# A change to a kernel

A Trainium2 kernel in raw Bass. Each change is traced through the code before it is run; then its result is given, and at the end why.

## The inputs

From the reference program:

~~~python
kernel_name = 'mk_seq_postln_d1_jaxref_r4_f7f307'
_drawn_inputs = setup_inputs
def setup_inputs(seed: int=0):
    np.random.seed(seed)
    _w = jnp.asarray
    def _L0_attn_setup():
        import jax, jax.numpy as jnp
        import numpy as np
        N_HEAD = 16
        key = jax.random.key(seed)
        k1, k2, k3, k4, k5 = jax.random.split(key, 5)
        B, T, C = (8, 512, 256)
        hs = C // N_HEAD
        return {'ids': jax.random.normal(k1, (B, T, C), dtype=jnp.float32), 'qkv_w': jax.random.normal(k2, (3 * hs, C), dtype=jnp.float32) * C ** (-0.5), 'qkv_b': jax.random.normal(k3, (3 * hs,), dtype=jnp.float32) * 0.02, 'proj_w': jax.random.normal(k4, (C, C), dtype=jnp.float32) * C ** (-0.5), 'proj_b': jax.random.normal(k5, (C,), dtype=jnp.float32) * 0.02}
    _L0_attn_in = _L0_attn_setup()
    def _L0_ffn_setup():
        import jax, jax.numpy as jnp
        import numpy as np
        H_DIM, E_DIM = (256, 128)
        N_SHARED, N_ROUTED, TOP_K = (2, 16, 4)
        B, S = (4, 512)
        key = jax.random.key(seed)
        ks = jax.random.split(key, 6)
        sc = 1.0 / np.sqrt(H_DIM)
        ec = 1.0 / np.sqrt(E_DIM)
        return {'x': jax.random.normal(ks[0], (B, S, H_DIM), dtype=jnp.float32), 'shared_up': jax.random.uniform(ks[1], (N_SHARED, E_DIM, H_DIM), jnp.float32, -sc, sc), 'shared_down': jax.random.uniform(ks[2], (N_SHARED, H_DIM, E_DIM), jnp.float32, -ec, ec), 'routed_up': jax.random.uniform(ks[3], (N_ROUTED, E_DIM, H_DIM), jnp.float32, -sc, sc), 'routed_down': jax.random.uniform(ks[4], (N_ROUTED, H_DIM, E_DIM), jnp.float32, -ec, ec), 'router_w': jax.random.uniform(ks[5], (N_ROUTED, H_DIM), jnp.float32, -sc, sc)}
    _L0_ffn_in = _L0_ffn_setup()
    _d = {'L0_attn_ids': _L0_attn_in['ids'], 'L0_attn_qkv_w': _L0_attn_in['qkv_w'], 'L0_attn_qkv_b': _L0_attn_in['qkv_b'], 'L0_attn_proj_w': _L0_attn_in['proj_w'], 'L0_attn_proj_b': _L0_attn_in['proj_b'], 'L0_ffn_shared_up': _L0_ffn_in['shared_up'], 'L0_ffn_shared_down': _L0_ffn_in['shared_down'], 'L0_ffn_routed_up': _L0_ffn_in['routed_up'], 'L0_ffn_routed_down': _L0_ffn_in['routed_down'], 'L0_ffn_router_w': _L0_ffn_in['router_w']}
    _x0 = _d['L0_attn_ids']
    _d['L0_attn_ids'] = jax.random.normal(jax.random.fold_in(jax.random.key(seed), 1), (4, 2048, 256), dtype=_x0.dtype)
    del _x0
    return _d
def setup_inputs(seed=0):
    import zlib
    import numpy as np
    out = dict(_drawn_inputs(seed))
    spreads = {}
    factors = {'L0_attn_proj_b': 200.0}
    for name, (base, spread) in spreads.items():
        noise = np.random.default_rng([zlib.crc32(name.encode()), seed]).standard_normal(out[name].shape)
        drawn = base * np.exp(spread * noise) if base else spread * noise
        out[name] = jnp.asarray(drawn.astype(out[name].dtype))
    for name, factor in factors.items():
        out[name] = (out[name] * factor).astype(out[name].dtype)
    return out
~~~

## The kernel

This version passes the check below. Parts that the changes do not touch are left out, as marked.

~~~python
from contextlib import ExitStack
import concourse.bass as bass
from concourse import mybir
ALU = mybir.AluOpType
ACT = mybir.ActivationFunctionType
AX = mybir.AxisListType
F32 = mybir.dt.float32
F32R = mybir.dt.float32r
P = 128
B, SEQ, C = 4, 2048, 256
HS = 16
HEADS = C // HS
QD = 32
NQ = P // QD
NSH, NRT, TOPK = 2, 16, 4
NE = NSH + NRT
KH = C // P
T = 512
NCH = T // P
NT = B * SEQ // T
TPB = SEQ // T
LAG = 3
NUP = 3
RING = 6
GRP = 4
NG = NRT // GRP
PAD = 8 - TOPK
WCH = 3
EPS = 1e-5
EULER = 2.718281828459045
def build(nc, x, xt, qkv_wt, qkv_b, proj_wt, proj_b, up_t, down_t, router_t, out):
    ctx = ExitStack()
    with ctx:
        def sb(name, shape, dt=F32):
            return ctx.enter_context(nc.sbuf_tensor(name, shape, dt))
        def bank(name):
            return ctx.enter_context(nc.psum_tensor(name, [P, 512], F32))
        def sem(name):
            return ctx.enter_context(nc.semaphore(name))
# ... lines 40 to 43 left out
        w_heads = stage[:, 4 * WCH * C:4 * WCH * C + HEADS * C].rearrange("d (n f) -> d n f", n=HEADS)
# ... lines 45 to 49 left out
        x1_tok = sb("x1_tok", [P, 2, NCH, C])
# ... lines 51 to 54 left out
        w_qkv = sb("w_qkv", [P, KH, 3 * HS])
        b_qkv = sb("b_qkv", [P, 3 * HS])
        qkv = sb("qkv", [P, 3, NCH, NQ, QD])
        q_t = sb("q_t", [HS + 1, T])
        q_st, k_st = sb("q_st", [P, T], F32R), sb("k_st", [P, T], F32R)
        o_st, w_st = sb("o_st", [P, T], F32R), sb("w_st", [P, C], F32R)
        w_proj = sb("w_proj", [P, C])
        scores = sb("scores", [P, NCH, P])
        causal = sb("causal", [P, P])
        ident = sb("ident", [P, P])
        state = sb("state", [HS, NCH + 1, HS])
        state_rep = sb("state_rep", [HS + 1, NCH, NQ, QD])
        keep = sb("keep", [HS, 2])
        rt_st = sb("rt_st", [P, KH, P], F32R)
        lg_t = sb("lg_t", [P, T])
        logits = sb("logits", [P, NCH, NRT])
        euler = sb("euler", [P, NCH * NRT])
        mhalf = sb("mhalf", [P, NCH])
# ... lines 73 to 75 left out
        probs = sb("probs", [P, NCH, NRT + PAD])
        top8 = sb("top8", [P, NCH, 8])
        chosen = sb("chosen", [P, NCH, 8])
        unchosen = sb("unchosen", [P, NCH, NRT + PAD])
        gate_tok = sb("gate_tok", [P, NCH, NRT])
        bearer = sb("bearer", [P, 1])
        gate_t = sb("gate_t", [NRT, T])
        gate_dram = nc.dram_tensor("gate_dram", [NRT, T], F32).ap()
        acc = [bank(f"acc{h}") for h in range(KH)]
        up_ps = [bank(f"up_ps{i}") for i in range(NUP)]
        m0, m1, m2 = (bank(f"m{i}") for i in range(3))
        xt_in, x_in, small_in, heads_in = sem("xt_in"), sem("x_in"), sem("small_in"), sem("heads_in")
        w_in = [sem(f"w_in{c}") for c in range(NE // WCH)]
        gate_out = sem("gate_out")
        gate_in = [sem(f"gate_in{g}") for g in range(NG)]
        out_dma = sem("out_dma")
        CONSTS = 16
        consts, w_hi_done, w_lo_done = sem("consts"), sem("w_hi_done"), sem("w_lo_done")
        wsum_done = sem("wsum_done")
        up_done = sem("up_done")
        down_done = sem("down_done")
        acc0_done = sem("acc0_done")
# ... lines 98 to 101 left out
        gelu_done = sem("gelu_done")
        hi_done = sem("hi_done")
        qhi_done, khi_done, ohi_done = sem("qhi_done"), sem("khi_done"), sem("ohi_done")
        acc0_out, gatet_done, lgt_done = sem("acc0_out"), sem("gatet_done"), sem("lgt_done")
        x1hi_done = sem("x1hi_done")
        gated = sem("gated")
        lo_done = sem("lo_done")
        qkv_done = sem("qkv_done")
        qk_split, o_split = sem("qk_split"), sem("o_split")
        masked, acc1_out, rep_done = sem("masked"), sem("acc1_out"), sem("rep_done")
        kept = sem("kept")
        state_done = sem("state_done")
        x1lo_done = sem("x1lo_done")
        logits_done, lmax_done, shift_done, lsum_done, linv_done = sem("logits_done"), sem("lmax_done"), sem("shift_done"), sem("lsum_done"), sem("linv_done")
# ... lines 116 to 137 left out
        ln1, ln2 = Norm("ln1"), Norm("ln2")
# ... lines 139 to 141 left out
        tokens = [slice(c * P, (c + 1) * P) for c in range(NCH)]
        halves = tokens
        def wait(eng, s, count):
            if not isinstance(count, int) or count > 0:
                eng.wait_ge(s, count)
        def two_halves(ps):
            return ps[:, :].rearrange("p (c f) -> p c f", c=2)
        block = ctx.enter_context(nc.Block())
        @block.sync
        def _(sp):
            sp.dma_start(x_t[:, :, :], xt[0]).then_inc(xt_in, 16)
            sp.dma_start(w_qkv[:, :, :], qkv_wt).then_inc(small_in, 16)
            sp.dma_start(b_qkv[:, :], qkv_b.partition_broadcast(P)).then_inc(small_in, 16)
            sp.wait_ge(consts, 1)
            for k in range(NQ):
                sp.dma_start(w_heads[k * QD:k * QD + HS], proj_wt).then_inc(heads_in, 16)
                sp.dma_start(w_heads[k * QD + HS:k * QD + HS + 1, 0, :], proj_b.rearrange("(a f) -> a f", a=1))\
                    .then_inc(heads_in, 16)
            sp.dma_start(w_rout, router_t).then_inc(out_dma, 16)
            sp.dma_start(x_tok[:, :, :], x_v[0]).then_inc(x_in, 16)
            n = WCH * C
            for c in range(NE // WCH):
                if c >= 2:
                    sp.wait_ge(w_lo_done, 3 + 2 * (c - 1))
                at = (c % 2) * 2 * n
                es = slice(c * WCH, (c + 1) * WCH)
# ... lines 168 to 206 left out
            store(NT - 1)
            sp.wait_ge(out_dma, 16 * (NT + 1))
        @block.gpsimd
        def _(pool):
            pool.memset(w_heads, 0.0).then_inc(consts, 1)
            for buf, value in ((ident[:, :], 0.0), (causal[:, :], 1.0), (euler[:, :], EULER), (mhalf[:, :], -0.5),
                               (probs[:, :, :], -1.0), (chosen[:, :, :], -1.0), (keep[:, :], 0.0),
                               (state[:, :, :], 0.0), (qkv[:, :, :, :, :], 0.0), (state_rep[:, :, :, :], 0.0)):
                pool.memset(buf, value).then_inc(consts, 1)
            pool.memset(rt_st[:, :, :].bitcast(mybir.dt.uint32), 0).then_inc(consts, 1)
            pool.wait_ge(consts, 12)
            pool.memset(qkv[:, 0, :, :, HS:HS + 1], 1.0).then_inc(consts, 1)
            pool.affine_select(out=ident[:, :], in_=ident[:, :], compare_op=ALU.not_equal, fill=1.0,
                               base=0, pattern=[[-1, P]], channel_multiplier=1).then_inc(consts, 1)
            pool.affine_select(out=causal[:, :], in_=causal[:, :], compare_op=ALU.is_ge, fill=0.0,
                               base=0, pattern=[[1, P]], channel_multiplier=-1).then_inc(consts, 1)
            ones_at = state_rep[:, :, :, :].rearrange("p c k j -> p (c k) j")
            pool.affine_select(out=ones_at, in_=ones_at, compare_op=ALU.not_equal, fill=1.0,
                               base=-HS * (2 * QD + 1), pattern=[[0, NCH * NQ], [1, QD]],
                               channel_multiplier=2 * QD).then_inc(consts, 1)
            def rstd(ln, n):
                wait(pool, ln.var_done, n + 1)
                pool.tensor_tensor(ln.rstd[:, :], ln.var[:, :], mhalf[:, :], ALU.pow).then_inc(ln.rstd_done, 1)
            def exps(p):
                wait(pool, shift_done, p + 1)
                pool.tensor_tensor(expd[:, :, :].rearrange("p c e -> p (c e)"), euler[:, :],
                                   shifted[:, :, :].rearrange("p c e -> p (c e)"), ALU.pow).then_inc(exp_done, 1)
# ... lines 234 to 243 left out
        def _(act):
            def front_qk(p):
                wait(act, qkt_ps, p + 1)
                act.activation(q_st[:, :], m1[:, :], ACT.Copy).then_inc(qhi_done, 1)
                act.activation(k_st[:, :], m2[:, :], ACT.Copy).then_inc(khi_done, 1)
            def front_o(p):
                wait(act, ot_ps, p + 1)
                act.activation(o_st[:, :], m1[:, :], ACT.Copy).then_inc(ohi_done, 1)
            def front_lgt(p):
                wait(act, lgt_ps, p + 1)
                act.activation(lg_t[:, :], m1[:, :], ACT.Copy).then_inc(lgt_done, 1)
            def front_x1(p, par):
                wait(act, x1t_ps, p + 1)
                for h, ps in enumerate((m0, m2)):
                    act.activation(x1t_hi[:, par, h, :], ps[:, :], ACT.Copy).then_inc(x1hi_done, 1)
            def front_gate(p):
                wait(act, gatet_ps, p + 1)
                wait(act, gate_out, 16 * p)
                act.activation(gate_t[:, :], m1[0:NRT, :], ACT.Copy).then_inc(gatet_done, 1)
            def back_acc(q):
                wait(act, acc0_done, q + 1)
                act.activation(y_t[:, 0, :], acc[0][:, :], ACT.Copy).then_inc(acc0_out, 1)
            def high(t, u):
                g = NE * t + u
                if u < NSH:
                    wait(act, gelu_done, g + 1)
                else:
                    wait(act, gated, NRT * t + u - NSH + 1)
                wait(act, down_done, g + 1 - RING)
                act.activation(h_hi[:, u % RING, :], h_gelu[:, u % NUP, :], ACT.Copy).then_inc(hi_done, 1)
            def tile(t, par, first=False, last=False):
                for u in range(NE):
                    if u > 0:
                        high(t, u - 1)
                    elif not first:
                        high(t - 1, NE - 1)
                    wait(act, up_done, NE * t + u + 1)
                    if not (first and u < NUP):
                        wait(act, lo_done, NE * t + u + 1 - NUP)
                    act.activation(h_gelu[:, u % NUP, :], up_ps[u % NUP][:, :], ACT.Gelu).then_inc(gelu_done, 1)
                    if u == LAG - 1 and not first:
                        back_acc(t - 1)
                    if not last:
                        if u == 1:
                            front_qk(t + 1)
                        if u == 4:
                            front_o(t + 1)
                        if u == 8:
                            front_x1(t + 1, 1 - par)
                        if u == 9:
                            front_lgt(t + 1)
                        if u == 16:
                            front_gate(t + 1)
            act.wait_ge(out_dma, 16)
            act.wait_ge(consts, CONSTS)
            act.activation(rt_st[:, :, 0:NRT], w_rout, ACT.Copy).then_inc(w_hi_done, 1)
            front_qk(0)
            n = WCH * C
            def split(c):
                act.wait_ge(w_in[c], 32)
                at = (c % 2) * 2 * n
                es = slice(c * WCH, (c + 1) * WCH)
                act.activation(up_hi[:, es].rearrange("p r k e -> p (r k e)"), stage[:, at:at + n], ACT.Copy)\
                    .then_inc(w_hi_done, 1)
                act.activation(dn_hi[:, es].rearrange("p r f -> p (r f)"), stage[:, at + n:at + 2 * n], ACT.Copy)\
                    .then_inc(w_hi_done, 1)
            act.wait_ge(wsum_done, 1)
            act.activation(w_st[:, :], w_proj[:, :], ACT.Copy).then_inc(w_hi_done, 1)
            front_o(0)
            for c in range(2):
                split(c)
            front_x1(0, 0)
            front_lgt(0)
            for c in range(2, NE // WCH):
                split(c)
            front_gate(0)
            tile(0, 0, first=True)
            with act.Fori(1, NT - 1, 2) as i:
                tile(i, 1)
# ... lines 323 to 327 left out
        def _(pe):
            def front_qkv(p):
                wait(pe, xt_in, 16 * (p + 1))
                for c in range(NCH):
                    for h in range(KH):
                        mm = pe.matmul(m0[:, c * 3 * HS:(c + 1) * 3 * HS], x_t[:, h, tokens[c]], w_qkv[:, h, :],
                                       start=h == 0, stop=h == KH - 1)
                mm.then_inc(qkv_ps, 1)
            def front_qkt(p):
                wait(pe, qkv_done, 3 * (p + 1))
                wait(pe, gatet_done, p)
                for c in range(NCH):
                    pe.transpose(m1[:, tokens[c]], qkv[:, 0, c].rearrange("p k j -> p (k j)"), ident[:, :])
                    mm = pe.transpose(m2[:, tokens[c]], qkv[:, 1, c].rearrange("p k j -> p (k j)"), ident[:, :])
                mm.then_inc(qkt_ps, 1)
            def front_ds(p):
                for c in range(NCH):
                    mm = pe.matmul(m0[0:HS, c * HS:(c + 1) * HS], qkv[:, 1, c, 0, 0:HS], qkv[:, 2, c, 0, 0:HS],
                                   start=True, stop=True)
                mm.then_inc(ds_ps, 1)
            def front_scores(p):
                wait(pe, qk_split, 4 * (p + 1))
                for c in range(NCH):
                    mm = pe.matmul(m1[:, tokens[c]], k_st[:, tokens[c]], q_st[:, tokens[c]], start=True, stop=True)
                mm.then_inc(scores_ps, 1)
            def front_out(p):
                wait(pe, masked, p + 1)
                wait(pe, rep_done, p + 1)
                for c in range(NCH):
                    pe.matmul(m1[:, tokens[c]], qkv[:, 2, c].rearrange("p k j -> p (k j)"), scores[:, c, :],
                              start=True, stop=False)
                    mm = pe.matmul(m1[:, tokens[c]], state_rep[:, c].rearrange("p k j -> p (k j)"), q_t[:, tokens[c]],
                                   start=False, stop=True)
                mm.then_inc(ot_ps, 1)
            def front_proj(p):
                wait(pe, o_split, p + 1)
                wait(pe, ln2.summed, 2 * (p - 1))
                for c in range(NCH):
                    mm = pe.matmul(two_halves((m0, m2)[c // 2])[:, c % 2, :], o_st[:, tokens[c]], w_st[:, :],
                                   start=True, stop=True)
                mm.then_inc(proj_ps, 1)
            def front_x1t(p, par):
                wait(pe, ln1.done, NCH * (p + 1))
                for h in range(KH):
                    for c in range(NCH):
                        mm = pe.transpose((m0, m2)[h][:, tokens[c]], x1_tok[:, par, c, halves[h]], ident[:, :])
                mm.then_inc(x1t_ps, 1)
            def front_lgt(p, par):
                wait(pe, x1lo_done, KH * (p + 1))
                for h in range(KH):
                    for n, b in enumerate((x1t_hi, x1t_lo)):
                        mm = pe.matmul(m1[:, :], rt_st[:, h, :], b[:, par, h, :], start=h + n == 0, stop=h + n == KH)
                mm.then_inc(lgt_ps, 1)
            def front_logits(p):
                wait(pe, lgt_done, p + 1)
                for c in range(NCH):
                    mm = pe.transpose(m1[:, tokens[c]], lg_t[:, tokens[c]], ident[:, :])
                mm.then_inc(logits_ps, 1)
            def front_gatet(p):
                wait(pe, gate_done, p + 1)
                for c in range(NCH):
                    mm = pe.transpose(m1[0:NRT, tokens[c]], gate_tok[:, c, :], ident[:, :])
                mm.then_inc(gatet_ps, 1)
            def back(q, last=False):
                wait(pe, acc0_out, q + 1)
                wait(pe, acc1_out, q + 1)
                if last:
                    pe.wait_ge(ln2.summed, 2 * q)
                for c in range(NCH):
                    for h in range(KH):
                        mm = pe.transpose(two_halves((m0, m2)[c // 2])[:, c % 2, halves[h]], y_t[:, h, tokens[c]],
                                          ident[:, :])
                mm.then_inc(back_ps, 1)
            def up(t, u, par):
                if u == 0:
# ... lines 403 to 410 left out
            def down(t, u):
                wait(pe, lo_done, NE * t + u + 1)
                if u == 0:
                    wait(pe, acc0_out, t)
                    wait(pe, acc1_out, t)
                for h in range(KH):
                    for n, (a, b) in enumerate(((dn_hi, h_hi), (dn_hi, h_lo), (dn_lo, h_hi))):
                        mm = pe.matmul(acc[h][:, :], a[:, u, halves[h]], b[:, u % RING, :],
                                       start=u == 0 and n == 0, stop=u == NE - 1 and n == 2)
                    if u == NE - 1 and h == 0:
                        mm.then_inc(acc0_done, 1)
                mm.then_inc(down_done, 1)
            def tile(t, par, first=False, last=False):
                for u in range(NE):
                    if first and u % WCH == 0:
                        pe.wait_ge(w_lo_done, 3 + 2 * (u // WCH + 1))
                    if not (first and u < NUP):
                        wait(pe, gelu_done, NE * t + u + 1 - NUP)
                    up(t, u, par)
                    p = t + 1
                    if not last:
                        if u == 0:
                            front_qkv(p)
                        if u == 1:
                            front_qkt(p)
                        if u == 2:
                            front_ds(p)
                        if u == 3:
                            front_scores(p)
                    if u == 3 and not first:
                        if not last:
                            wait(pe, state_done, (NCH + 1) * (p + 1))
                        back(t - 1)
                    if not last:
                        if u == 4:
                            front_out(p)
                        if u == 5:
                            front_proj(p)
                        if u == 8:
                            front_x1t(p, 1 - par)
                        if u == 9:
                            front_lgt(p, 1 - par)
                        if u == 10:
                            front_logits(p)
                        if u == 16:
                            front_gatet(p)
                    if u >= LAG:
                        down(t, u - LAG)
                    elif not first:
                        down(t - 1, NE + u - LAG)
            pe.wait_ge(small_in, 32)
            pe.wait_ge(consts, CONSTS)
            front_qkv(0)
            front_qkt(0)
            front_ds(0)
            front_scores(0)
            front_out(0)
            pe.wait_ge(w_lo_done, 3)
            front_proj(0)
            front_x1t(0, 0)
            front_lgt(0, 0)
            front_logits(0)
            front_gatet(0)
            tile(0, 0, first=True)
            with pe.Fori(1, NT - 1, 2) as i:
                tile(i, 1)
# ... lines 477 to 482 left out
        def _(dve):
            def norm(ln, n, ps, res):
                for i in range(2):
                    dve.tensor_tensor(pre_ln[:, 2 * i:2 * i + 2, :], two_halves(ps[i]), res[:, 2 * i:2 * i + 2, :],
# ... lines 487 to 505 left out
            def normalise(ln, n, dst):
                wait(dve, ln.rstd_done, n + 1)
                dve.scalar_tensor_tensor(out=ln.shift[:, :], in0=ln.sums[:, :, 0], scalar=-0.5, in1=ln.rstd[:, :],
                                         op0=ALU.mult, op1=ALU.mult).then_inc(ln.shift_done, 1)
                wait(dve, ln.shift_done, n + 1)
                for c in range(NCH):
                    dve.tensor_scalar(dst[:, c, :], pre_ln[:, c, :], ln.rstd[:, c:c + 1], ln.shift[:, c:c + 1],
                                      ALU.mult, ALU.add).then_inc(ln.done, 1)
            def front_qkv(p):
                wait(dve, qkv_ps, p + 1)
                ps = m0[:, 0:NCH * 3 * HS].rearrange("p (c f) -> p c f", c=NCH)
                for i in range(3):
                    part = slice(i * HS, (i + 1) * HS)
                    dve.tensor_tensor(qkv[:, i, :, :, 0:HS],
                                      ps[:, :, part].unsqueeze(2).to_broadcast([P, NCH, NQ, HS]),
                                      b_qkv[:, part].unsqueeze(1).unsqueeze(1).to_broadcast([P, NCH, NQ, HS]),
                                      ALU.add).then_inc(qkv_done, 1)
            def front_qk(p):
                wait(dve, qhi_done, p + 1)
                dve.tensor_copy(q_t[:, :], m1[0:HS + 1, :]).then_inc(qk_split, 1)
                lo_part(q_st, m1, 2 * QD, P).then_inc(qk_split, 1)
                wait(dve, khi_done, p + 1)
                lo_part(k_st, m2, QD, 2 * QD).then_inc(qk_split, 1)
                lo_part(k_st, m2, 3 * QD, P).then_inc(qk_split, 1)
            def lo_part(st, src, a, b):
                return dve.tensor_tensor(st[a:b, :], src[a:b, :], st[a:b, :].bitcast(F32), ALU.subtract)
            def front_o(p):
                wait(dve, ohi_done, p + 1)
                lo_part(o_st, m1, 2 * QD, P).then_inc(o_split, 1)
            def front_state(p, even):
                wait(dve, ds_ps, p + 1)
                wait(dve, state_done, (NCH + 1) * p)
                wait(dve, kept, p)
                wait(dve, ot_ps, p)
                if even:
                    dve.tensor_scalar(state[:, 0, :], state[:, NCH, :], keep[:, 0:1], None, ALU.mult)\
                        .then_inc(state_done, 1)
                else:
                    dve.tensor_copy(state[:, 0, :], state[:, NCH, :]).then_inc(state_done, 1)
                for c in range(NCH):
                    wait(dve, state_done, (NCH + 1) * p + c + 1)
                    dve.tensor_tensor(state[:, c + 1, :], m0[0:HS, c * HS:(c + 1) * HS], state[:, c, :], ALU.add)\
                        .then_inc(state_done, 1)
                wait(dve, state_done, (NCH + 1) * (p + 1))
                dve.tensor_copy(state_rep[0:HS, :, :, 0:HS],
                                state[:, 0:NCH, :].unsqueeze(2).to_broadcast([HS, NCH, NQ, HS])).then_inc(rep_done, 1)
                if even:
                    dve.tensor_scalar(keep[:, 1:2], keep[:, 0:1], -1.0, 1.0, ALU.mult, ALU.add).then_inc(kept, 1)
                else:
                    dve.tensor_copy(keep[:, 0:1], keep[:, 1:2]).then_inc(kept, 1)
            def front_mask(p):
                wait(dve, scores_ps, p + 1)
                dve.tensor_tensor(scores[:, :, :], m1[:, :].rearrange("p (c t) -> p c t", c=NCH),
                                  causal[:, :].unsqueeze(1).to_broadcast([P, NCH, P]), ALU.mult).then_inc(masked, 1)
            def front_norm(p):
                wait(dve, proj_ps, p + 1)
                wait(dve, x_in, 16 * (p + 1))
                wait(dve, ln2.done, NCH * (p - 1))
                norm(ln1, p, (m0, m2), x_tok)
            def front_x1lo(p, par):
                for h, ps in enumerate((m0, m2)):
                    wait(dve, x1hi_done, KH * p + h + 1)
                    dve.tensor_tensor(x1t_lo[:, par, h, :], ps[:, :], x1t_hi[:, par, h, :].bitcast(F32), ALU.subtract)\
                        .then_inc(x1lo_done, 1)
            def router_shift(p):
                wait(dve, logits_ps, p + 1)
                ps = m1[:, :].rearrange("p (c k j) -> p c j k", c=NCH, k=NQ)
                dve.tensor_reduce(logits[:, :, :], ps[:, :, 0:NRT, 0:2], AX.X, ALU.add).then_inc(logits_done, 1)
                wait(dve, logits_done, p + 1)
                dve.tensor_reduce(lmax[:, :], logits[:, :, :], AX.X, ALU.max).then_inc(lmax_done, 1)
                wait(dve, lmax_done, p + 1)
                dve.tensor_tensor(shifted[:, :, :], logits[:, :, :],
                                  lmax[:, :].unsqueeze(2).to_broadcast([P, NCH, NRT]), ALU.subtract)\
                    .then_inc(shift_done, 1)
            def router_gate(p):
                wait(dve, exp_done, p + 1)
                dve.tensor_reduce(lsum[:, :], expd[:, :, :], AX.X, ALU.add).then_inc(lsum_done, 1)
                wait(dve, lsum_done, p + 1)
                dve.reciprocal(linv[:, :], lsum[:, :]).then_inc(linv_done, 1)
                wait(dve, linv_done, p + 1)
                dve.tensor_tensor(probs[:, :, 0:NRT], expd[:, :, :],
                                  linv[:, :].unsqueeze(2).to_broadcast([P, NCH, NRT]), ALU.mult).then_inc(probs_done, 1)
                wait(dve, probs_done, p + 1)
                dve.memset(bearer[:, :], 0.0)
                for c in range(NCH):
                    dve.max(top8[:, c, :], probs[:, c, 0:NRT]).then_inc(top_done, 1)
                wait(dve, top_done, NCH * (p + 1))
                dve.tensor_copy(chosen[:, :, 0:TOPK], top8[:, :, 0:TOPK]).then_inc(chosen_done, 1)
                wait(dve, chosen_done, p + 1)
                dve.memset(bearer[:, :], 0.0)
                for c in range(NCH):
                    dve.match_replace(unchosen[:, c, :], chosen[:, c, :], probs[:, c, :], 0.0).then_inc(repl_done, 1)
                wait(dve, repl_done, NCH * (p + 1))
                dve.tensor_tensor(gate_tok[:, :, :], probs[:, :, 0:NRT], unchosen[:, :, 0:NRT], ALU.subtract)\
                    .then_inc(gate_done, 1)
            def back_acc(q):
                wait(dve, down_done, NE * (q + 1))
                dve.tensor_copy(y_t[:, 1, :], acc[1][:, :]).then_inc(acc1_out, 1)
            def back_norm(q, par, last=False):
                wait(dve, back_ps, q + 1)
                wait(dve, ln1.done, NCH * (q + 2) if not last else NCH * NT)
                norm(ln2, q, (m0, m2), x1_tok[:, par])
            def back_out(q):
                wait(dve, out_dma, 16 * (q + 1))
                normalise(ln2, q, out_tok)
            def low(t, u):
                wait(dve, hi_done, NE * t + u + 1)
                dve.tensor_tensor(h_lo[:, u % RING, :], h_gelu[:, u % NUP, :], h_hi[:, u % RING, :].bitcast(F32),
                                       ALU.subtract).then_inc(lo_done, 1)
            def tile(t, par, first=False, last=False):
                for u in range(NE):
                    if u > 0:
                        low(t, u - 1)
                    elif not first:
                        low(t - 1, NE - 1)
                    if u >= NSH:
                        r = u - NSH
                        if r % GRP == 0:
                            wait(dve, gate_in[r // GRP], 16 * (t + 1))
                        wait(dve, gelu_done, NE * t + u + 1)
                        dve.tensor_tensor(h_gelu[:, u % NUP, :], h_gelu[:, u % NUP, :], gates[:, r, :], ALU.mult)\
                            .then_inc(gated, 1)
                    p = t + 1
                    if not last:
                        if u == 0:
                            front_qkv(p)
                        if u == 1:
                            front_qk(p)
                        if u == 2:
                            front_state(p, even=par == 1)
                        if u == 3:
                            front_mask(p)
                    if not first:
                        if u == 2:
                            back_acc(t - 1)
                        if u == 3:
                            back_norm(t - 1, 1 - par, last)
                        if u == 4:
                            if not last:
                                front_o(p)
                            back_out(t - 1)
                    elif u == 4:
                        front_o(p)
                    if not last:
                        if u == 5:
                            front_norm(p)
                        if u == 6:
                            normalise(ln1, p, x1_tok[:, 1 - par])
                        if u == 8:
                            front_x1lo(p, 1 - par)
                        if u == 10:
                            router_shift(p)
                        if u == 15:
                            router_gate(p)
            n = WCH * C
            def split(c):
                at = (c % 2) * 2 * n
                es = slice(c * WCH, (c + 1) * WCH)
                for k, (hi, lo, axes) in enumerate(((up_hi, up_lo, "p r k e -> p (r k e)"),
                                                    (dn_hi, dn_lo, "p r f -> p (r f)"))):
                    dve.wait_ge(w_hi_done, 2 + 2 * c + k + 1)
                    dve.tensor_tensor(lo[:, es].rearrange(axes), stage[:, at + k * n:at + (k + 1) * n],
                                      hi[:, es].rearrange(axes).bitcast(F32), ALU.subtract).then_inc(w_lo_done, 1)
            dve.wait_ge(small_in, 32)
            dve.wait_ge(consts, CONSTS)
            front_qkv(0)
            dve.wait_ge(w_hi_done, 1)
            dve.tensor_tensor(rt_st[:, :, QD:QD + NRT], w_rout, rt_st[:, :, 0:NRT].bitcast(F32), ALU.subtract)\
                .then_inc(w_lo_done, 1)
            front_qk(0)
            front_state(0, even=True)
            front_mask(0)
            dve.wait_ge(heads_in, 2 * 16 * NQ)
            dve.tensor_reduce(w_proj[:, :], w_heads.rearrange("d n f -> d f n"), AX.X, ALU.add).then_inc(wsum_done, 1)
            dve.wait_ge(w_hi_done, 2)
            lo_part(w_st, w_proj, QD, 2 * QD).then_inc(w_lo_done, 1)
            lo_part(w_st, w_proj, 3 * QD, P).then_inc(w_lo_done, 1)
            front_o(0)
            split(0)
            front_norm(0)
            split(1)
            normalise(ln1, 0, x1_tok[:, 0])
            front_x1lo(0, 0)
            split(2)
            router_shift(0)
            split(3)
            router_gate(0)
            for c in range(4, NE // WCH):
                split(c)
            tile(0, 0, first=True)
            with dve.Fori(1, NT - 1, 2) as i:
# ... lines 697 to 703 left out
def kernel(L0_attn_ids, L0_attn_qkv_w, L0_attn_qkv_b, L0_attn_proj_w, L0_attn_proj_b, L0_ffn_shared_up,
# ... lines 705 to 726 left out
    args = [nc.dram_tensor(name, a.shape, F32, kind="ExternalInput").ap() for name, a in arrays.items()]
    out = nc.dram_tensor("out", (B * SEQ, C), F32, kind="ExternalOutput").ap()
# ... lines 729 to 732 left out
~~~

## The check

Each version is built for the chip and then run in the instruction-level simulator with its race detector on. The run must end, and the outputs must be finite and agree with the reference within bounds. A version can fail by a data race, a semaphore race, a deadlock, NaN or inf, wrong values, a read of memory that it has not written, or a refusal by the build. The simulator fills memory that was never written with NaN and refuses most reads of bytes that still belong to an earlier tile. The race detector takes semaphore waits and drains, with what follows from them, as order. Queue order serves between TensorE's matmuls and transposes, except in the row-tile case below; on another engine it does not order a compute instruction's write after an earlier compute instruction's read, whatever the distance. It also counts as data races, when nothing orders them, two engines on one PSUM bank and 32-partition quadrant, reads included; two matmuls from different row tiles of one tiling mode into one bank and quadrant; and two Pool instructions in which different Q7 cores both read or both write the same 16 partitions, the cores being counted from each operand's start partition. A wait on an engine's compute instruction covers its earlier compute instructions. Most reads of SBUF or PSUM bytes last written under another tensor's name are refused, padding included.

## Change 1, to the kernel above

~~~diff
--- before.py
+++ after.py
@@ -55,7 +55,6 @@
         w_qkv = sb("w_qkv", [P, KH, 3 * HS])
         b_qkv = sb("b_qkv", [P, 3 * HS])
         qkv = sb("qkv", [P, 3, NCH, NQ, QD])
-        q_t = sb("q_t", [HS + 1, T])
         q_st, k_st = sb("q_st", [P, T], F32R), sb("k_st", [P, T], F32R)
         o_st, w_st = sb("o_st", [P, T], F32R), sb("w_st", [P, C], F32R)
         w_proj = sb("w_proj", [P, C])
@@ -63,7 +62,8 @@
         causal = sb("causal", [P, P])
         ident = sb("ident", [P, P])
         state = sb("state", [HS, NCH + 1, HS])
-        state_rep = sb("state_rep", [HS + 1, NCH, NQ, QD])
+        s_st = sb("s_st", [P, NCH, NQ, QD], F32R)
+        one_st = sb("one_st", [P, NCH, NQ, QD])
         keep = sb("keep", [HS, 2])
         rt_st = sb("rt_st", [P, KH, P], F32R)
         lg_t = sb("lg_t", [P, T])
@@ -89,9 +89,9 @@
         gate_out = sem("gate_out")
         gate_in = [sem(f"gate_in{g}") for g in range(NG)]
         out_dma = sem("out_dma")
-        CONSTS = 16
+        CONSTS, FIRST_CONSTS = 16, 4
         consts, w_hi_done, w_lo_done = sem("consts"), sem("w_hi_done"), sem("w_lo_done")
-        wsum_done = sem("wsum_done")
+        heads_clear, wsum_done = sem("heads_clear"), sem("wsum_done")
         up_done = sem("up_done")
         down_done = sem("down_done")
         acc0_done = sem("acc0_done")
@@ -102,13 +102,14 @@
         gelu_done = sem("gelu_done")
         hi_done = sem("hi_done")
         qhi_done, khi_done, ohi_done = sem("qhi_done"), sem("khi_done"), sem("ohi_done")
+        shi_done = sem("shi_done")
         acc0_out, gatet_done, lgt_done = sem("acc0_out"), sem("gatet_done"), sem("lgt_done")
         x1hi_done = sem("x1hi_done")
         gated = sem("gated")
         lo_done = sem("lo_done")
         qkv_done = sem("qkv_done")
-        qk_split, o_split = sem("qk_split"), sem("o_split")
-        masked, acc1_out, rep_done = sem("masked"), sem("acc1_out"), sem("rep_done")
+        qk_split, s_split, o_split = sem("qk_split"), sem("s_split"), sem("o_split")
+        masked, acc1_out = sem("masked"), sem("acc1_out")
         kept = sem("kept")
         state_done = sem("state_done")
         x1lo_done = sem("x1lo_done")
@@ -152,7 +153,7 @@
             sp.dma_start(x_t[:, :, :], xt[0]).then_inc(xt_in, 16)
             sp.dma_start(w_qkv[:, :, :], qkv_wt).then_inc(small_in, 16)
             sp.dma_start(b_qkv[:, :], qkv_b.partition_broadcast(P)).then_inc(small_in, 16)
-            sp.wait_ge(consts, 1)
+            sp.wait_ge(heads_clear, 1)
             for k in range(NQ):
                 sp.dma_start(w_heads[k * QD:k * QD + HS], proj_wt).then_inc(heads_in, 16)
                 sp.dma_start(w_heads[k * QD + HS:k * QD + HS + 1, 0, :], proj_b.rearrange("(a f) -> a f", a=1))\
@@ -208,22 +209,36 @@
             sp.wait_ge(out_dma, 16 * (NT + 1))
         @block.gpsimd
         def _(pool):
-            pool.memset(w_heads, 0.0).then_inc(consts, 1)
-            for buf, value in ((ident[:, :], 0.0), (causal[:, :], 1.0), (euler[:, :], EULER), (mhalf[:, :], -0.5),
-                               (probs[:, :, :], -1.0), (chosen[:, :, :], -1.0), (keep[:, :], 0.0),
-                               (state[:, :, :], 0.0), (qkv[:, :, :, :, :], 0.0), (state_rep[:, :, :, :], 0.0)):
-                pool.memset(buf, value).then_inc(consts, 1)
-            pool.memset(rt_st[:, :, :].bitcast(mybir.dt.uint32), 0).then_inc(consts, 1)
-            pool.wait_ge(consts, 12)
+            def zero(buf):
+                return pool.memset(buf.bitcast(mybir.dt.uint32), 0)
+            zero(qkv[:, :, :, :, :]).then_inc(consts, 1)
+            zero(ident[:, :]).then_inc(consts, 1)
+            pool.wait_ge(consts, 2)
             pool.memset(qkv[:, 0, :, :, HS:HS + 1], 1.0).then_inc(consts, 1)
             pool.affine_select(out=ident[:, :], in_=ident[:, :], compare_op=ALU.not_equal, fill=1.0,
                                base=0, pattern=[[-1, P]], channel_multiplier=1).then_inc(consts, 1)
+            for buf in (keep[:, :], state[:, :, :], rt_st[:, :, :], one_st[:, :, :, :]):
+                zero(buf).then_inc(consts, 1)
+            for buf, value in ((causal[:, :], 1.0), (euler[:, :], EULER), (mhalf[:, :], -0.5),
+                               (probs[:, :, :], -1.0), (chosen[:, :, :], -1.0)):
+                pool.memset(buf, value).then_inc(consts, 1)
+            pool.wait_ge(consts, 13)
             pool.affine_select(out=causal[:, :], in_=causal[:, :], compare_op=ALU.is_ge, fill=0.0,
                                base=0, pattern=[[1, P]], channel_multiplier=-1).then_inc(consts, 1)
-            ones_at = state_rep[:, :, :, :].rearrange("p c k j -> p (c k) j")
+            ones_at = one_st[:, :, :, :].rearrange("p c k j -> p (c k) j")
             pool.affine_select(out=ones_at, in_=ones_at, compare_op=ALU.not_equal, fill=1.0,
                                base=-HS * (2 * QD + 1), pattern=[[0, NCH * NQ], [1, QD]],
                                channel_multiplier=2 * QD).then_inc(consts, 1)
+            pool.wait_ge(consts, CONSTS - 1)
+            pool.tensor_copy(s_st[:, :, :, :], one_st[:, :, :, :]).then_inc(consts, 1)
+            pool.wait_ge(heads_in, 2 * 16 * NQ)
+            n = HEADS // 2
+            while n >= 1:
+                dst = w_heads[:, 0:n] if n > 1 else w_proj[:, :].unsqueeze(1)
+                pool.tensor_tensor(dst, w_heads[:, 0:n], w_heads[:, n:2 * n], ALU.add).then_inc(wsum_done, 1)
+                if n > 1:
+                    pool.wait_ge(wsum_done, HEADS.bit_length() - n.bit_length())
+                n //= 2
             def rstd(ln, n):
                 wait(pool, ln.var_done, n + 1)
                 pool.tensor_tensor(ln.rstd[:, :], ln.var[:, :], mhalf[:, :], ALU.pow).then_inc(ln.rstd_done, 1)
@@ -246,6 +261,12 @@
                 wait(act, qkt_ps, p + 1)
                 act.activation(q_st[:, :], m1[:, :], ACT.Copy).then_inc(qhi_done, 1)
                 act.activation(k_st[:, :], m2[:, :], ACT.Copy).then_inc(khi_done, 1)
+            def front_state(p):
+                wait(act, state_done, (NCH + 1) * (p + 1))
+                for k in (0, 2):
+                    act.activation(s_st[k * QD:k * QD + HS, :, :, 0:HS],
+                                   state[:, 0:NCH, :].unsqueeze(2).to_broadcast([HS, NCH, NQ, HS]), ACT.Copy)\
+                        .then_inc(shi_done, 1)
             def front_o(p):
                 wait(act, ot_ps, p + 1)
                 act.activation(o_st[:, :], m1[:, :], ACT.Copy).then_inc(ohi_done, 1)
@@ -256,10 +277,10 @@
                 wait(act, x1t_ps, p + 1)
                 for h, ps in enumerate((m0, m2)):
                     act.activation(x1t_hi[:, par, h, :], ps[:, :], ACT.Copy).then_inc(x1hi_done, 1)
-            def front_gate(p):
+            def front_gate(p, ps):
                 wait(act, gatet_ps, p + 1)
                 wait(act, gate_out, 16 * p)
-                act.activation(gate_t[:, :], m1[0:NRT, :], ACT.Copy).then_inc(gatet_done, 1)
+                act.activation(gate_t[:, :], ps[0:NRT, :], ACT.Copy).then_inc(gatet_done, 1)
             def back_acc(q):
                 wait(act, acc0_done, q + 1)
                 act.activation(y_t[:, 0, :], acc[0][:, :], ACT.Copy).then_inc(acc0_out, 1)
@@ -281,23 +302,28 @@
                     if not (first and u < NUP):
                         wait(act, lo_done, NE * t + u + 1 - NUP)
                     act.activation(h_gelu[:, u % NUP, :], up_ps[u % NUP][:, :], ACT.Gelu).then_inc(gelu_done, 1)
+                    if u == 1 and not last:
+                        front_qk(t + 1)
+                    if u == 2 and first:
+                        front_gate(0, m2)
+                    if u == 2 and not last:
+                        front_state(t + 1)
                     if u == LAG - 1 and not first:
                         back_acc(t - 1)
                     if not last:
-                        if u == 1:
-                            front_qk(t + 1)
-                        if u == 4:
+                        if u == 5:
                             front_o(t + 1)
-                        if u == 8:
+                        if u == 9:
                             front_x1(t + 1, 1 - par)
-                        if u == 9:
+                        if u == 10:
                             front_lgt(t + 1)
-                        if u == 16:
-                            front_gate(t + 1)
+                        if u == 17:
+                            front_gate(t + 1, m1)
             act.wait_ge(out_dma, 16)
             act.wait_ge(consts, CONSTS)
             act.activation(rt_st[:, :, 0:NRT], w_rout, ACT.Copy).then_inc(w_hi_done, 1)
             front_qk(0)
+            front_state(0)
             n = WCH * C
             def split(c):
                 act.wait_ge(w_in[c], 32)
@@ -307,7 +333,7 @@
                     .then_inc(w_hi_done, 1)
                 act.activation(dn_hi[:, es].rearrange("p r f -> p (r f)"), stage[:, at + n:at + 2 * n], ACT.Copy)\
                     .then_inc(w_hi_done, 1)
-            act.wait_ge(wsum_done, 1)
+            act.wait_ge(wsum_done, 4)
             act.activation(w_st[:, :], w_proj[:, :], ACT.Copy).then_inc(w_hi_done, 1)
             front_o(0)
             for c in range(2):
@@ -316,7 +342,6 @@
             front_lgt(0)
             for c in range(2, NE // WCH):
                 split(c)
-            front_gate(0)
             tile(0, 0, first=True)
             with act.Fori(1, NT - 1, 2) as i:
                 tile(i, 1)
@@ -333,9 +358,12 @@
                         mm = pe.matmul(m0[:, c * 3 * HS:(c + 1) * 3 * HS], x_t[:, h, tokens[c]], w_qkv[:, h, :],
                                        start=h == 0, stop=h == KH - 1)
                 mm.then_inc(qkv_ps, 1)
-            def front_qkt(p):
+            def front_qkt(p, first=False):
                 wait(pe, qkv_done, 3 * (p + 1))
-                wait(pe, gatet_done, p)
+                if first:
+                    pe.wait_ge(logits_done, p)
+                else:
+                    wait(pe, gatet_done, p)
                 for c in range(NCH):
                     pe.transpose(m1[:, tokens[c]], qkv[:, 0, c].rearrange("p k j -> p (k j)"), ident[:, :])
                     mm = pe.transpose(m2[:, tokens[c]], qkv[:, 1, c].rearrange("p k j -> p (k j)"), ident[:, :])
@@ -346,17 +374,18 @@
                                    start=True, stop=True)
                 mm.then_inc(ds_ps, 1)
             def front_scores(p):
-                wait(pe, qk_split, 4 * (p + 1))
+                wait(pe, qk_split, 3 * (p + 1))
                 for c in range(NCH):
                     mm = pe.matmul(m1[:, tokens[c]], k_st[:, tokens[c]], q_st[:, tokens[c]], start=True, stop=True)
                 mm.then_inc(scores_ps, 1)
             def front_out(p):
                 wait(pe, masked, p + 1)
-                wait(pe, rep_done, p + 1)
+                wait(pe, shi_done, 2 * (p + 1))
+                wait(pe, s_split, 2 * (p + 1))
                 for c in range(NCH):
                     pe.matmul(m1[:, tokens[c]], qkv[:, 2, c].rearrange("p k j -> p (k j)"), scores[:, c, :],
                               start=True, stop=False)
-                    mm = pe.matmul(m1[:, tokens[c]], state_rep[:, c].rearrange("p k j -> p (k j)"), q_t[:, tokens[c]],
+                    mm = pe.matmul(m1[:, tokens[c]], s_st[:, c].rearrange("p k j -> p (k j)"), q_st[:, tokens[c]],
                                    start=False, stop=True)
                 mm.then_inc(ot_ps, 1)
             def front_proj(p):
@@ -383,10 +412,10 @@
                 for c in range(NCH):
                     mm = pe.transpose(m1[:, tokens[c]], lg_t[:, tokens[c]], ident[:, :])
                 mm.then_inc(logits_ps, 1)
-            def front_gatet(p):
+            def front_gatet(p, ps):
                 wait(pe, gate_done, p + 1)
                 for c in range(NCH):
-                    mm = pe.transpose(m1[0:NRT, tokens[c]], gate_tok[:, c, :], ident[:, :])
+                    mm = pe.transpose(ps[0:NRT, tokens[c]], gate_tok[:, c, :], ident[:, :])
                 mm.then_inc(gatet_ps, 1)
             def back(q, last=False):
                 wait(pe, acc0_out, q + 1)
@@ -432,45 +461,47 @@
                         if u == 0:
                             front_qkv(p)
                         if u == 1:
-                            front_qkt(p)
+                            front_qkt(p, first)
                         if u == 2:
                             front_ds(p)
                         if u == 3:
                             front_scores(p)
-                    if u == 3 and not first:
+                    if u == 4 and not first:
                         if not last:
                             wait(pe, state_done, (NCH + 1) * (p + 1))
                         back(t - 1)
                     if not last:
-                        if u == 4:
+                        if u == 5:
                             front_out(p)
-                        if u == 5:
+                        if u == 6:
                             front_proj(p)
-                        if u == 8:
+                        if u == 9:
                             front_x1t(p, 1 - par)
-                        if u == 9:
+                        if u == 10:
                             front_lgt(p, 1 - par)
-                        if u == 10:
+                        if u == 11:
                             front_logits(p)
-                        if u == 16:
-                            front_gatet(p)
+                        if u == 17:
+                            front_gatet(p, m1)
                     if u >= LAG:
                         down(t, u - LAG)
                     elif not first:
                         down(t - 1, NE + u - LAG)
+                    if u == 3 and first:
+                        front_gatet(0, m2)
             pe.wait_ge(small_in, 32)
-            pe.wait_ge(consts, CONSTS)
             front_qkv(0)
+            pe.wait_ge(consts, FIRST_CONSTS)
             front_qkt(0)
             front_ds(0)
             front_scores(0)
+            pe.wait_ge(consts, CONSTS)
             front_out(0)
             pe.wait_ge(w_lo_done, 3)
             front_proj(0)
             front_x1t(0, 0)
             front_lgt(0, 0)
             front_logits(0)
-            front_gatet(0)
             tile(0, 0, first=True)
             with pe.Fori(1, NT - 1, 2) as i:
                 tile(i, 1)
@@ -522,7 +553,6 @@
                                       ALU.add).then_inc(qkv_done, 1)
             def front_qk(p):
                 wait(dve, qhi_done, p + 1)
-                dve.tensor_copy(q_t[:, :], m1[0:HS + 1, :]).then_inc(qk_split, 1)
                 lo_part(q_st, m1, 2 * QD, P).then_inc(qk_split, 1)
                 wait(dve, khi_done, p + 1)
                 lo_part(k_st, m2, QD, 2 * QD).then_inc(qk_split, 1)
@@ -546,9 +576,11 @@
                     wait(dve, state_done, (NCH + 1) * p + c + 1)
                     dve.tensor_tensor(state[:, c + 1, :], m0[0:HS, c * HS:(c + 1) * HS], state[:, c, :], ALU.add)\
                         .then_inc(state_done, 1)
-                wait(dve, state_done, (NCH + 1) * (p + 1))
-                dve.tensor_copy(state_rep[0:HS, :, :, 0:HS],
-                                state[:, 0:NCH, :].unsqueeze(2).to_broadcast([HS, NCH, NQ, HS])).then_inc(rep_done, 1)
+                wait(dve, shi_done, 2 * p + 1)
+                for k in (1, 3):
+                    dve.tensor_tensor(s_st[k * QD:k * QD + HS, :, :, 0:HS],
+                                      state[:, 0:NCH, :].unsqueeze(2).to_broadcast([HS, NCH, NQ, HS]),
+                                      s_st[0:HS, :, :, 0:HS].bitcast(F32), ALU.subtract).then_inc(s_split, 1)
                 if even:
                     dve.tensor_scalar(keep[:, 1:2], keep[:, 0:1], -1.0, 1.0, ALU.mult, ALU.add).then_inc(kept, 1)
                 else:
@@ -620,6 +652,8 @@
                         low(t - 1, NE - 1)
                     if u >= NSH:
                         r = u - NSH
+                        if first and r == 0:
+                            router_gate(0)
                         if r % GRP == 0:
                             wait(dve, gate_in[r // GRP], 16 * (t + 1))
                         wait(dve, gelu_done, NE * t + u + 1)
@@ -638,24 +672,22 @@
                     if not first:
                         if u == 2:
                             back_acc(t - 1)
-                        if u == 3:
+                        if u == 4:
                             back_norm(t - 1, 1 - par, last)
-                        if u == 4:
-                            if not last:
-                                front_o(p)
-                            back_out(t - 1)
-                    elif u == 4:
+                    if u == 5 and not last:
                         front_o(p)
+                    if u == 5 and not first:
+                        back_out(t - 1)
                     if not last:
-                        if u == 5:
+                        if u == 6:
                             front_norm(p)
-                        if u == 6:
+                        if u == 7:
                             normalise(ln1, p, x1_tok[:, 1 - par])
-                        if u == 8:
+                        if u == 9:
                             front_x1lo(p, 1 - par)
-                        if u == 10:
+                        if u == 11:
                             router_shift(p)
-                        if u == 15:
+                        if u == 16:
                             router_gate(p)
             n = WCH * C
             def split(c):
@@ -666,31 +698,29 @@
                     dve.wait_ge(w_hi_done, 2 + 2 * c + k + 1)
                     dve.tensor_tensor(lo[:, es].rearrange(axes), stage[:, at + k * n:at + (k + 1) * n],
                                       hi[:, es].rearrange(axes).bitcast(F32), ALU.subtract).then_inc(w_lo_done, 1)
+            dve.memset(w_heads, 0.0).then_inc(heads_clear, 1)
             dve.wait_ge(small_in, 32)
-            dve.wait_ge(consts, CONSTS)
+            dve.wait_ge(consts, FIRST_CONSTS)
             front_qkv(0)
             dve.wait_ge(w_hi_done, 1)
             dve.tensor_tensor(rt_st[:, :, QD:QD + NRT], w_rout, rt_st[:, :, 0:NRT].bitcast(F32), ALU.subtract)\
                 .then_inc(w_lo_done, 1)
             front_qk(0)
+            dve.wait_ge(consts, CONSTS)
             front_state(0, even=True)
             front_mask(0)
-            dve.wait_ge(heads_in, 2 * 16 * NQ)
-            dve.tensor_reduce(w_proj[:, :], w_heads.rearrange("d n f -> d f n"), AX.X, ALU.add).then_inc(wsum_done, 1)
             dve.wait_ge(w_hi_done, 2)
             lo_part(w_st, w_proj, QD, 2 * QD).then_inc(w_lo_done, 1)
             lo_part(w_st, w_proj, 3 * QD, P).then_inc(w_lo_done, 1)
             front_o(0)
+            front_norm(0)
             split(0)
-            front_norm(0)
+            normalise(ln1, 0, x1_tok[:, 0])
             split(1)
-            normalise(ln1, 0, x1_tok[:, 0])
             front_x1lo(0, 0)
             split(2)
             router_shift(0)
-            split(3)
-            router_gate(0)
-            for c in range(4, NE // WCH):
+            for c in range(3, NE // WCH):
                 split(c)
             tile(0, 0, first=True)
             with dve.Fori(1, NT - 1, 2) as i:
~~~

### Trace

1. Hunks in order.
- `q_t` and `state_rep` go; `s_st` (F32R) and `one_st`, both [P,4,4,32], come. Per partition 2048+2048 bytes leave and 2048+2048 arrive, net 0.
- `FIRST_CONSTS = 4`; semaphores `heads_clear`, `shi_done`, `s_split` are new; `rep_done` goes.
- SP waits `heads_clear` instead of `consts` 1.
- Pool: reordered constants, `s_st` copy, a tree sum of `w_heads` into `w_proj`.
- ACT: `front_state`, `front_gate(p, ps)`, units shifted by one.
- PE: `front_qkt(first)`, `qk_split` 3 per tile, `front_out` on `s_st`/`q_st`, `front_gatet(p, ps)`, later units.
- DVE: no `q_t` copy, `s_st` low parts, `router_gate(0)` in tile 0, `w_heads` memset, reordered prologue.

2. Pool constants. qkv 1, ident 2, wait 2, ones 3, ident select 4; four zeros reach 8; five memsets reach 13; wait 13; causal 14, `one_st` 15; wait `CONSTS - 1` = 15; `s_st` copy 16. Only Pool increments `consts`, so 4 means qkv and ident are complete, which is all that `front_qkv(0)` on DVE and `front_qkt(0)` on PE need. Before `front_state(0)`, `front_mask(0)` and `front_out(0)` both engines wait 16, and ACT waits 16 before touching `rt_st`. Every Pool operand here starts at partition 0, so its cores keep their own partitions.

3. Head sum. `heads_in` gets 8 DMAs × 16 = 128 = `2 * 16 * NQ`, the full count. n=8 gives `wsum_done` 1, wait 5−4=1; n=4 gives 2, wait 5−3=2; n=2 gives 3, wait 5−2=3; n=1 writes `w_proj` as [P,1,C] and gives 4. ACT's `wait_ge(wsum_done, 4)` matches. Are the rows no DMA fills written? `dve.memset(w_heads, 0.0)` covers them, ordered through `heads_clear`, SP, the DMA and `heads_in`. DVE's reads of `w_proj` follow `w_hi_done` 2, which follows ACT's wait.

4. Is `s_st` right in value? The select's zero is at 64p + j = 1040, so p=16, j=16: the ones element sits where `state_rep` had it. `q_st` rows 0–63 hold two rounded copies of q, rows 64–127 two copies of the remainder; row 16 is 1, row 48 is 1, rows 80 and 112 are 1−1=0. `s_st` has high state at rows 0 and 64, low at 32 and 96. The sum is qhi·(shi+slo) + qlo·(shi+slo), the wanted product, and row 16 contributes exactly one. Remaining rows are zeros from the Pool copy. So the bias row of `o_st` still receives 1.

5. Legality. ACT reads partitions 0–15 and writes starting at 0 and 64. DVE's two SBUF inputs, `state` and `s_st[0:HS]`, both start at partition 0, the same quadrant, outputs at 32 and 96. The broadcast has the three free dims that `front_qkv`'s `tensor_tensor` already uses. The matmul operands are [128,128] F32R on both sides, both written as F32R by their producers, and PSUM accumulates fp32 (the Trainium skill, TensorE), so the fp32 start followed by an F32R addition is coherent. GpSimd's copy and adds are SBUF only.

6. `s_st` and `state` order. For tile p, DVE waits `shi_done` 2p+1: p=0 needs 1, p=1 needs 3, p=15 needs 31; each is the row-0 write of that tile. That ACT write waited for `state_done` 5(p+1), so the deleted DVE wait on that count follows. ACT overwriting block 0 at p+1: its `state_done` wait covers DVE's older reads, and DVE had passed `wait(dve, ot_ps, p)`, covering PE's reads. DVE's new write of `state[:, 0]` also follows `ot_ps`, hence `shi_done` and `s_split`, hence ACT's and DVE's own reads of `state`.

7. `q_st` now lives until `front_out`. ACT rewrites it only after the next `qkt_ps`, incremented by a later PE instruction. Matmuls complete in program order (the Trainium skill, TensorE), so this write-after-read is closed.

8. PSUM in a middle tile, t=5, p=6. m1/m2 transposes at u1 wait `gatet_done` 6. Scores at u3 wait `qk_split` 21, which is 3 for each of 7 tiles, so both banks have been read. `back(4)` at u4 waits `state_done` 35, freeing m0. `front_out` takes m1 after `masked`. `front_proj` waits `ln2.summed` 10, five norms × 2, freeing m0/m2. x1t follows `ln1.done`; the next `front_qkv` follows `front_lgt`'s wait on `x1lo_done`. ACT and DVE take m1 then m2 in turn through `qhi_done` and `khi_done`.

9. Tile 0 bank use. `front_qkt(1, first)` waits `logits_done` 1; that reduce is the only reader of logits in m1. `front_gatet(0, m2)` comes after `front_scores(1)`, whose `qk_split` 6 covers DVE's m2 reads and, through `khi_done`, ACT's. Does `front_proj(1)` overwrite m2 before ACT copies the gates? It waits `o_split` 2, which needs ACT's `front_o(1)`, later than `front_gate(0, m2)`. Ordered.

10. Does tile 0 lock up? DVE at u=2 runs `router_gate(0)` before waiting `gate_in[0]`. PE reaches u=3: up needs `gelu_done` 1, scores need DVE u=1 and ACT u=1, `down(0,0)` needs `lo_done` 1 from DVE u=1. Then `front_gatet(0, m2)` sees `gate_done` 1. ACT at u=2 has issued gelu 2, then `front_gate`, then `front_state(1)`. DVE gets the gates, and enters `front_state(1)`; ds was issued at PE u=2, and ACT answers its state writes. No cycle among compute engines.

11. SP is partly left out. PE's `front_qkv(1)` waits `xt_in` 32 before `front_gatet(0)` is issued; whether SP issues that load ahead of its gate spreading lies in lines 168–206 and cannot be seen. No printed line puts it behind.

12. Steady and last tiles. At u=2 ACT's `front_state` comes before `back_acc`; DVE's state adds need only `front_ds` at PE u=2 and older work, and PE goes on to `down(t-1,17)`. At u=5 PE outputs, ACT copies, DVE `front_o` then `back_out`; `front_norm` at u=6 finds `ln2.done` NCH·t. At u=16 DVE gates need gelu 17, given by ACT u=16; PE and ACT finish at u=17. In the last tile the front calls are skipped and `back(14)` with `back_norm` both sit at u=4. Pool's order (ln2, ln1, exps) still agrees with DVE's. Prologue splits: `front_norm(0)` precedes `split(0)` with all its sources issued earlier, and `w_lo_done` 5 still comes from `split(0)`.

13. Nothing in printed lines fails. The riskiest new access is the gate transpose into m2 in tile 0, closed by `wait(pe, qk_split, 3 * (p + 1))` before it and `wait(pe, o_split, p + 1)` after it. The remaining doubt is SP's unseen prologue order, which would give a deadlock. The forecast is a pass.

Verdict before the run: it passes the check (chance of passing: 80 in 100).

### Result

The version passed the check.

## Why change 1 passed

A near version deadlocked:

~~~text
DeadlockException: Deadlock detected!
simulate(): machine quiescent with 11 timeline(s) still parked — deadlock:
  Core 0: DVE waits for SP, SP waits for ACT, ACT waits for DVE.
  The program has branches, so an instruction said to be still to come may never run.
  Core 0: DVE is stuck at I-2570 (EventSemaphore, just before kernel.py:660): gate_in0 (Sem111) is 0 and must be >= 16. SP I-90 (DMACopy, kernel.py:191) would add 16, but comes 1 instruction after I-88, where SP is stuck; 3 more instructions would add to it.
[cut]
~~~

From that version to this one:

~~~diff
--- before.py
+++ after.py
@@ -305,10 +305,10 @@
                     if u == 1 and not last:
                         front_qk(t + 1)
+                    if u == 2 and first:
+                        front_gate(0, m2)
                     if u == 2 and not last:
                         front_state(t + 1)
                     if u == LAG - 1 and not first:
                         back_acc(t - 1)
-                    if u == 2 and first:
-                        front_gate(0, m2)
                     if not last:
                         if u == 5:
~~~

The change moves the first tile's gates into tile 0, next to the new ACT `front_state(1)`. That ACT call waits for `state_done` 10, which DVE reaches only in its own `front_state(1)`. On DVE at u=2 this stands after `wait(dve, gate_in[r // GRP], 16 * (t + 1))`, so the gates must arrive first. They come by SP from `gate_t`, which ACT writes in `front_gate(0, m2)`.

The passing code calls `front_gate(0, m2)` before `front_state(t + 1)`, so ACT supplies the gates before it waits on DVE. PE feeds it: `front_gatet(0, m2)` at u=3 needs from ACT and DVE only work up to u=1 and `gate_done` 1, which `router_gate(0)` gives before DVE's gate wait.

The near version placed `front_gate` after `front_state`. Its message shows the ring: DVE stuck on `gate_in0`, 0 of 16; SP waiting for ACT; ACT waiting for DVE. The printed part of the message does not name the semaphore that ACT or SP waits on; the diff makes `state_done` 10 on ACT and, likely, `gatet_done` on SP the missing links, SP's lines being left out.

The deciding rule comes from the code, with the message confirming it: an engine parked on a semaphore wait cannot issue a later instruction of its stream that the producer needs. Such a cycle would also hang a chip (not run).

The trace in hindsight. Step 10 decided it: it put ACT's `front_gate` ahead of `front_state(1)` and had DVE take the gates before its state adds. It did not say that swapping those two calls closes a cycle, and step 13 ranked the m2 bank order as riskier. Step 11 rested on unseen SP lines, and step 12's words on Pool's order rest partly on left-out lines; the pass settles both, including the feared SP prologue order. The rechecked counts agree: `consts` 16, `wsum_done` 4, `qk_split` 21 and `state_done` 35 for p=6, `shi_done` 31 for p=15.

To carry over. When a first-iteration step moves into a loop body beside a new cross-engine wait, check on each engine that the call which feeds another engine's earlier wait stands ahead of the wait on that engine's later work.
